# A change to a kernel

A Trainium2 kernel in raw Bass. Each change is traced through the code before it is run; then its result is given, and at the end why.

## The inputs

The reference program's inputs, by name, type and shape:

~~~text
x: float32 [32, 128, 128]
condB_deltat: float32 [32]
itok_B_0_6: int32 [32]
L0_cond_amplitudes: float32 [64]
L0_cond_frequencies: float32 [64]
L0_ffn_weight: float32 [128, 128]
L0_ffn_aux_weight1: float32 [128, 128]
L0_ffn_aux_weight2: float32 [128, 128]
L0_ffn_bias: float32 [128]
L1_cond_down_w: float32 [8, 128, 128]
L1_cond_down_b: float32 [8, 128]
L1_cond_up_w: float32 [8, 128, 128]
L1_cond_up_b: float32 [8, 128]
L1_cond_ln_g: float32 [8, 128]
L1_cond_ln_b: float32 [8, 128]
L1_ffn_Wr: float32 [8, 128]
L1_ffn_br: float32 [8]
L1_ffn_W1: float32 [8, 512, 128]
L1_ffn_b1: float32 [8, 512]
L1_ffn_W2: float32 [8, 128, 512]
L1_ffn_b2: float32 [8, 128]
~~~

## The kernel

This version passes the check below. Parts that the changes do not touch are left out, as marked.

~~~python
from contextlib import ExitStack
import concourse.bass as bass
from concourse import mybir
P = 128
BATCHES = 32
TOKENS = BATCHES * P
EXPERTS = 8
PROFILES = 8
FF = 512
CHUNKS = FF // P
GB = 4
GROUPS = BATCHES // GB
GN = GB * P
PART = 2 * GB
PITCH = TOKENS + P
# ... lines 16 to 21 stand in the diff
ID = 2 * P
NO_TOKEN = float(1 << 20)
CW = 260
# ... lines 25 to 35 left out
SP, PE, DVE = mybir.EngineType.SP, mybir.EngineType.PE, mybir.EngineType.DVE
ROUND = 1.5 * 2.0 ** 23
def adaln_moe(nc, xT, w0, bias0, waves, prof, cond, wr, br, w1, w2, b2, out):
    rows_d = nc.dram_tensor("expert_rows", (DUMMY + P, ROW), F32).ap()
    out_rows = out.rearrange("b s d -> (b s) d")
    with ExitStack() as ctx:
        def sb(name, shape, dt=F32):
            return ctx.enter_context(nc.sbuf_tensor(name, shape, dt))
        def sem(name):
            return ctx.enter_context(nc.semaphore(name))
# ... lines 46 to 57 left out
        ident = sb("ident", [P, P])
        swap = sb("swap", [P, P])
        before = sb("before", [P, P], BF16)
# ... lines 61 to 69 left out
        ang, turns, red, cosr, sin_t, cos_t, amp_t = (trig[:, i, :] for i in range(7))
        cs = sb("cs", [P, 2, BATCHES])
        rot_c = sb("rot_c", [P, 2, GB, P])
        rot = sb("rot", [P, 2, GB, P])
# ... lines 74 to 81 left out
        stats = sb("stats", [P, 2, GB, 6])
# ... lines 83 to 89 left out
        first = sb("first", [P, GB])
# ... lines 91 to 94 left out
        slot = sb("slot", [P, BATCHES], I32)
# ... lines 96 to 105 left out
        pastw = sb("pastw", [1, TILES, EXPERTS])
        tsum = sb("tsum", [1, TILES])
        esum = sb("esum", [1, TILES])
        pad_row = sb("pad_row", [1, EXPERTS], I32)
        tile_e = sb("tile_e", [1, TILES], I32)
        tile_r = sb("tile_r", [1, TILES], I32)
        rows = sb("rows", [P, 3, ROW])
        ids = sb("ids", [P, 6], I32)
        zero_i = sb("zero_i", [P, 1], I32)
        tileT = sb("tileT", [P, 3, P])
# ... lines 116 to 134 stand in the diff
        d_small = sem("d_small")
        d_x = [sem(f"d_x{g}") for g in range(GROUPS)]
        d_cond = [sem(f"d_cond{g}") for g in range(GROUPS)]
        d_experts = sem("d_experts")
        d_scatter = sem("d_scatter")
        d_late = sem("d_late")
# ... lines 141 to 147 stand in the diff
        s_wp = sem("s_wp")
        s_wpc = sem("s_wpc")
        s_chain = sem("s_chain")
        s_red = sem("s_red")
        s_amp = sem("s_amp")
        s_cs = sem("s_cs")
# ... lines 154 to 159 stand in the diff
        s_h = sem("s_h")
        s_tanh = sem("s_tanh")
        s_x1T = sem("s_x1T")
# ... lines 163 to 165 left out
        s_zc = sem("s_zc")
        s_y = sem("s_y")
        s_yc = sem("s_yc")
# ... lines 169 to 173 left out
        s_yhat = sem("s_yhat")
        s_nT = sem("s_nT")
        s_nTc = sem("s_nTc")
        s_nr = sem("s_nr")
        s_nrc = sem("s_nrc")
# ... lines 179 to 189 left out
        s_tiles = sem("s_tiles")
# ... lines 191 to 196 left out
        s_hloc = sem("s_hloc")
        s_hhic = sem("s_hhic")
        s_out = sem("s_out")
        s_res = sem("s_res")
        s_taken = sem("s_taken")
        s_resid = sem("s_resid")
        PICKS = 5
        N_CONST = 18
        N_ALL = N_CONST + 1
        block = ctx.enter_context(nc.Block(no_gpsimd_drain=True))
        def loaded(engine, table, first, high, n=3):
            at = slice(first, first + n) if isinstance(first, int) else bass.ds(first, n)
            return nc.values_load_multi_w_load_instructions(
                table[0:1, at], engines=(engine,), min_val=0, max_val=high,
# ... lines 211 to 221 stand in the diff
            sp.dma_start(prof_s[:, :], prof.rearrange("(a n) -> a n", a=1)).then_inc(d_prof, 16)
            sp.dma_start(x1T[:, 0, :], xT[:, 0:GN]).then_inc(d_x[0], 16)
            sp.dma_start(x1T[:, 1, :], xT[:, GN:2 * GN]).then_inc(d_x[1], 16)
            sp.wait_ge(d_prof, 16)
            for g in range(GROUPS):
                profiles = nc.values_load_multi_w_load_instructions(
                    prof_s[0:1, g * GB:(g + 1) * GB], engines=(SP,), min_val=0, max_val=PROFILES - 1)[1]
                for b, p in enumerate(profiles, g * GB):
# ... lines 230 to 233 left out
            sp.dma_start(w1_s[:, :, 0:EB], w1).then_inc(d_experts, 16)
            sp.dma_start(w1_s[:, :, EB:EW], b2.partition_broadcast(P)).then_inc(d_experts, 16)
            sp.dma_start(w2_s[:, :, :, :], w2).then_inc(d_experts, 16)
            def load_rows(k, r):
                sp.dma_start(rows[:, k, :], rows_d[bass.ds(r, P), :]).then_inc(d_rows[k], 16)
            sp.wait_ge(s_tiles, 1)
            starts = loaded(SP, tile_r, 0, DUMMY)
            sp.wait_ge(d_scatter, 16 * SOONER * GB)
            for t in range(3):
                load_rows(t, starts[t])
            def slot_free(tiles_done):
                sp.wait_ge(s_tT, tiles_done)
                sp.wait_ge(s_taken, tiles_done)
                sp.wait_ge(s_resid, tiles_done)
# ... lines 248 to 266 left out
            sp.wait_ge(s_tiles, 2)
            sp.wait_ge(d_late, 16 * (BATCHES - SOONER * GB))
# ... lines 269 to 272 left out
        def _(pool):
# ... lines 274 to 287 left out
            def amplitudes(part):
                at = slice(part * PART, (part + 1) * PART)
                pool.tensor_tensor(amp_t[:, at], amp_s.broadcast_to((P, PART)), delta_s[:, at], ALU.pow)\
                    .then_inc(s_amp, 1)
            def cos_part(g):
                pool.wait_ge(s_cs, 2 * (g * GB // PART + 1))
                if g >= 2:
                    pool.wait_ge(s_rot, GB * (g - 1))
                pool.tensor_tensor(rot_c[:, g % 2, :, :], ident[:, :].unsqueeze(1).broadcast_to((P, GB, P)),
                                   cs[:, 0, g * GB:(g + 1) * GB].unsqueeze(2).broadcast_to((P, GB, P)),
                                   ALU.mult).then_inc(s_rotc, 1)
# ... lines 299 to 302 left out
            def routing_constants():
                pool.affine_select(out=before[:, :], in_=before[:, :], compare_op=ALU.is_gt, fill=0.0, base=0,
                                   pattern=[[1, P]], channel_multiplier=-1).then_inc(s_const, 1)
                pool.memset(pad[:, ID:ID + 1].bitcast(I32), int(NO_TOKEN)).then_inc(s_const, 1)
                pool.iota(falling[:, :, :], pattern=[[0, GB], [-1, EXPERTS]], base=EXPERTS, channel_multiplier=0,
                          allow_small_or_imprecise_dtypes=True).then_inc(s_const, 1)
                pool.iota(area[:, :], pattern=[[PITCH, EXPERTS]], base=0, channel_multiplier=0,
                          allow_small_or_imprecise_dtypes=True).then_inc(s_const, 1)
                pool.iota(tau[:, :], pattern=[[1, TILES]], base=0, channel_multiplier=0,
                          allow_small_or_imprecise_dtypes=True).then_inc(s_const, 1)
                pool.iota(tau128[:, :], pattern=[[P, TILES]], base=0, channel_multiplier=0,
                          allow_small_or_imprecise_dtypes=True).then_inc(s_const, 1)
                pool.memset(payload[:, :, ID:ROW], 0.0).then_inc(s_const, 1)
                pool.memset(ones_8[:, :], 1.0).then_inc(s_const, 1)
                pool.memset(zero_i[:, :], 0).then_inc(s_const, 1)
                pool.wait_ge(s_const, N_CONST)
                pool.iota(payload[:, :, ID].bitcast(I32), pattern=[[P, BATCHES]], base=0, channel_multiplier=1)\
                    .then_inc(s_const, 1)
                pool.dma_start(rows_d[DUMMY:DUMMY + P, :], pad[:, :]).then_inc(d_dummy, 16)
            def add_x(g):
                pool.wait_ge(s_tanh, g + 1)
                pool.wait_ge(s_u, g + 1)
                pool.tensor_tensor(x1T[:, g, :], x1T[:, g, :], tanh_s[:, g % 2, :], ALU.add).then_inc(s_x1T, 1)
            def deviation(g):
                pool.wait_ge(s_var, g + 1)
                pool.tensor_tensor(rstd[:, g % 2, :], vareps[:, g % 2, :], neg_half[:, :], ALU.pow)\
                    .then_inc(s_rstd, 1)
            def scatter(g, batches=range(GB)):
                pool.wait_ge(s_slot, g + 1)
                pool.wait_ge(s_nrc, g + 1)
                pool.wait_ge(s_x1c, g + 1)
                pool.wait_ge(s_const, N_ALL)
                for b in (g * GB + i for i in batches):
                    pool.indirect_dma_start(
                        out=rows_d, out_offset=bass.IndirectOffsetOnAxis(ap=slot[:, b:b + 1], axis=0),
                        in_=payload[:, b, :], in_offset=None)\
                        .then_inc(d_scatter if g < SOONER else d_late, 16)
            last_token = pool.to_reg(TOKENS - 1)
            def take_ids(k, i, arrivals):
                pool.wait_ge(d_rows[k], arrivals)
                pool.tensor_tensor(ids[:, i:i + 1], rows[:, k, ID:ID + 1].bitcast(I32), zero_i[:, :], ALU.add)\
                    .then_inc(s_taken, 1)
            def store(k, i):
                pool.indirect_dma_start(
# ... lines 347 to 391 stand in the diff
            act.wait_ge(s_const, 6)
            nc.scalar.activation(warm[:, 0:1], neg_half[:, 0:1], ACT.Sin)
            act.dma_start(bias0_s[:, :], bias0.rearrange("(p a) -> p a", a=1)).then_inc(d_small, 16)
            act.dma_start(wr_s[:, :], wr).then_inc(d_small, 16)
            act.dma_start(br_s[:, :], br.partition_broadcast(P)).then_inc(d_small, 16)
            act.wait_ge(s_t1, 1)
            nc.scalar.activation(t1[:, :], ps_u[:, 0:P], ACT.Copy).then_inc(s_t1c, 1)
            act.wait_ge(s_wp, 1)
            nc.scalar.activation(wp[:, :], ps_h[:, 0:P], ACT.Copy).then_inc(s_wpc, 1)
            act.wait_ge(s_chain, 6)
# ... lines 402 to 407 stand in the diff
                    act.wait_ge(s_h, g - 1)
                nc.scalar.activation(u[:, g % 2, :], ps_u[:, :], ACT.Copy).then_inc(s_uc, 1)
            def tanh(g):
                act.wait_ge(s_h, g + 1)
                if g >= 2:
                    act.wait_ge(s_x1T, g - 1)
                nc.scalar.activation(tanh_s[:, g % 2, :], ps_h[:, :], ACT.Tanh, bias=bias0_s[:, 0:1])\
                    .then_inc(s_tanh, 1)
            def copy_x1(g):
                act.wait_ge(s_x1, g + 1)
                nc.scalar.activation(payload[:, g * GB:(g + 1) * GB, P:2 * P],
                                     ps_x1[:, :].rearrange("p (b d) -> p b d", b=GB), ACT.Copy).then_inc(s_x1c, 1)
            def relu_z(g):
                act.wait_ge(s_z, g + 1)
                if g >= 2:
                    act.wait_ge(s_y, g - 1)
                for b in range(g * GB, g * GB + GB):
                    op = nc.scalar.activation(zT[:, g % 2, cols(b)], ps_z[:, cols(b)], ACT.Relu,
                                              bias=cond_s[:, b, 2 * P:2 * P + 1])
                op.then_inc(s_zc, 1)
            def gain(g):
                act.wait_ge(s_nT, g + 1)
                if g >= 2:
                    act.wait_ge(s_log, g - 1)
                for b in range(g * GB, g * GB + GB):
                    op = nc.scalar.activation(xnT[:, g % 2, cols(b)], ps_n[:, cols(b)], ACT.Identity,
                                              scale=cond_s[:, b, 2 * P + 2:2 * P + 3],
                                              bias=cond_s[:, b, 2 * P + 3:2 * P + 4])
                op.then_inc(s_nTc, 1)
            def copy_xn(g):
                act.wait_ge(s_nr, g + 1)
                nc.scalar.activation(payload[:, g * GB:(g + 1) * GB, 0:P],
                                     ps_nr[:, :].rearrange("p (b d) -> p b d", b=GB), ACT.Copy).then_inc(s_nrc, 1)
            def copy_tile(k, tiles_done):
                act.wait_ge(s_tT, tiles_done)
                nc.scalar.activation(tileT[:, k, :], ps_t[:, k * P:(k + 1) * P], ACT.Copy).then_inc(s_tTc, 1)
            def relu_lo(k, tiles_done):
                act.wait_ge(s_hlo, tiles_done)
                for c in range(CHUNKS // 2):
                    op = nc.scalar.activation(hT[:, k, c * P:(c + 1) * P], ps_lo[:, c * P:(c + 1) * P],
# ... lines 448 to 465 stand in the diff
            relu_lo((TILES - 1) % 3, TILES)
        @block.tensor
        def _(pe):
            def keep_clock(bank_free, n):
                for _ in range(n):
                    nc.tensor.matmul(bank_free[:, 0:P], ones_b[:, :], ones_b[:, :], start=True, stop=True)
            pe.wait_ge(s_const, 6)
            keep_clock(ps_z, 24)
# ... lines 474 to 477 left out
            nc.tensor.matmul(ps_h[:, 0:P], w0_s[:, 0, :], t1[:, :], start=True, stop=True).then_inc(s_wp, 1)
            keep_clock(ps_z, 6)
            pe.wait_ge(s_wpc, 1)
            pe.wait_ge(s_const, 9)
            def mul_w(g):
# ... lines 483 to 491 left out
            def rotate(g):
                pe.wait_ge(s_uc, g + 1)
                pe.wait_ge(s_rot, GB * (g + 1))
                if g >= 1:
                    pe.wait_ge(s_tanh, g)
                for i in range(GB):
                    op = nc.tensor.matmul(ps_h[:, i * P:(i + 1) * P], u[:, g % 2, i * P:(i + 1) * P],
                                          rot[:, g % 2, i, :], start=True, stop=True)
                op.then_inc(s_h, 1)
            def turn_x1(g):
                pe.wait_ge(s_x1T, g + 1)
                if g >= 1:
                    pe.wait_ge(s_x1c, g)
                pe.wait_ge(s_uc, min(g + 2, GROUPS))
                for i in range(GB):
                    op = nc.tensor.transpose(ps_x1[:, i * P:(i + 1) * P], x1T[:, g, i * P:(i + 1) * P], ident[:, :])
                op.then_inc(s_x1, 1)
            def down(g):
                pe.wait_ge(d_cond[g], 16 * GB)
# ... lines 511 to 518 stand in the diff
                op.then_inc(s_z, 1)
            def up(g):
                pe.wait_ge(s_zc, g + 1)
                if g >= 1:
                    pe.wait_ge(s_yc, GB * g)
                for b in range(g * GB, g * GB + GB):
                    op = nc.tensor.matmul(ps_y[:, cols(b)], cond_s[:, b, P:2 * P], zT[:, g % 2, cols(b)],
                                          start=True, stop=True)
                op.then_inc(s_y, 1)
            def turn_y(g):
                pe.wait_ge(s_yc, GB * (g + 1))
                if g >= 2:
                    pe.wait_ge(s_yhat, g - 1)
                for i in range(GB):
                    op = nc.tensor.transpose(ps_yr[g % 2][:, i * P:(i + 1) * P], yT[:, g % 2, i * P:(i + 1) * P],
                                             ident[:, :])
                op.then_inc(s_yr, 1)
# ... lines 536 to 542 stand in the diff
                op.then_inc(s_nT, 1)
            def route(g):
                pe.wait_ge(s_nTc, g + 1)
                if g >= 1:
                    pe.wait_ge(s_slot, g)
                for i in range(GB):
# ... lines 549 to 557 stand in the diff
                op.then_inc(s_nr, 1)
            def prefix(g):
                pe.wait_ge(s_onehot, g + 1)
                pe.wait_ge(s_const, N_CONST)
# ... lines 562 to 574 left out
                if g in (SOONER - 1, GROUPS - 1):
                    pe.wait_ge(s_seen, g + 2)
                    op = nc.tensor.matmul(ps_cnt, ones_b[:, :], seen[:, (g + 1) % 2, :], start=True, stop=True,
                                          skip_group_check=True)
                op.then_inc(s_pre, 1)
# ... lines 580 to 585 stand in the diff
                for half, used, done in ((ps_lo, s_hloc, s_hlo), (ps_hi, s_hhic, s_hhi)):
                    if read is not None:
                        pe.wait_ge(used, read)
                    for c in range(CHUNKS // 2) if half is ps_lo else range(CHUNKS // 2, CHUNKS):
                        op = nc.tensor.matmul(half[:, c * P:(c + 1) * P], stage[:, k, c * P:(c + 1) * P],
                                              tileT[:, k, :], start=True, stop=True)
                    op.then_inc(done, 1)
            def output(k, e, tiles_ready, freed=None):
                pe.wait_ge(s_hloc, tiles_ready)
                pe.wait_ge(s_hhic, tiles_ready)
                if freed is not None:
                    pe.wait_ge(s_res, freed)
                for c in range(CHUNKS):
                    w2_e = w2_s[:, bass.ds(e, 1), c, :].rearrange("p a d -> p (a d)")
                    op = nc.tensor.matmul(ps_out[k][:, 0:P], hT[:, k, c * P:(c + 1) * P], w2_e,
# ... lines 601 to 637 stand in the diff
                        hidden((k + 1) % 3, j * 3 + (k + 2), j * 3 + (k + 1))
                        turn_tile((k + 2) % 3, j * 16 + (16 if k == 0 else 32))
# ... lines 640 to 646 stand in the diff
            hidden((TILES - 2) % 3, TILES - 1, TILES - 2)
            turn_tile((TILES - 1) % 3, 16 * (TILES // 3))
            output((TILES - 3) % 3, expert[0], TILES - 2, TILES - 5)
            hidden((TILES - 1) % 3, TILES, TILES - 1)
            output((TILES - 2) % 3, expert[1], TILES - 1, TILES - 4)
            output((TILES - 1) % 3, expert[2], TILES, TILES - 3)
        @block.vector
        def _(dve):
# ... lines 655 to 666 left out
            nc.vector.scalar_tensor_tensor(out=red, in0=turns, scalar=-TWO_PI_C, in1=ang,
                                           op0=ALU.mult, op1=ALU.add).then_inc(s_red, 1)
# ... lines 669 to 671 left out
            nc.vector.tensor_scalar(turns, red, -1.0, None, ALU.mult).then_inc(s_red, 1)
            dve.wait_ge(s_red, 3)
            nc.vector.tensor_tensor(ang, red, turns, ALU.max).then_inc(s_red, 1)
            dve.wait_ge(s_red, 4)
            nc.vector.tensor_scalar(cosr, ang, -1.0, 1.5707963267948966, ALU.mult, ALU.add).then_inc(s_chain, 1)
            dve.wait_ge(s_sin, 2)
            def tables(part):
                dve.wait_ge(s_amp, part + 1)
                for row, wave in enumerate((cos_t, sin_t)):
                    at = slice(part * PART, (part + 1) * PART)
                    nc.vector.tensor_tensor(cs[:, row, at], wave[:, at], amp_t[:, at], ALU.mult).then_inc(s_cs, 1)
            def build_rot(g, i):
# ... lines 684 to 691 stand in the diff
                b = g * GB + i
                nc.vector.scalar_tensor_tensor(out=rot[:, g % 2, i, :], in0=swap[:, :],
                                               scalar=cs[:, 1, b:b + 1], in1=rot_c[:, g % 2, i, :],
                                               op0=ALU.mult, op1=ALU.add).then_inc(s_rot, 1)
            def add_y(g, i):
# ... lines 697 to 702 left out
                nc.vector.scalar_tensor_tensor(out=yT[:, g % 2, cols(b)], in0=ps_y[:, cols(b)],
                                               scalar=cond_s[:, b, 2 * P + 1:2 * P + 2],
                                               in1=x1T[:, g, cols(b)], op0=ALU.add, op1=ALU.add).then_inc(s_yc, 1)
            def moments(g):
# ... lines 707 to 714 left out
            def add_eps(g):
                dve.wait_ge(s_mv, g + 1)
                nc.vector.tensor_scalar(vareps[:, g % 2, :], mv[:, g % 2, :, 1], EPS, None, ALU.add)\
                    .then_inc(s_var, 1)
            def normalise(g):
# ... lines 720 to 727 left out
                op.then_inc(s_yhat, 1)
            def wide(t):
                return t.unsqueeze(2).broadcast_to((P, GB, EXPERTS))
            def pick(g, part):
                if part == 0:
# ... lines 733 to 735 left out
                    nc.vector.tensor_tensor(logits[:, :, :], ps_log.rearrange("p (b e) -> p b e", b=GB),
                                            br_s[:, :].unsqueeze(1).broadcast_to((P, GB, EXPERTS)),
                                            ALU.add).then_inc(s_pick, 1)
# ... lines 739 to 754 left out
            def count(g, part):
# ... lines 756 to 763 left out
            def find_slot(g, part):
# ... lines 765 to 801 left out
            def sooner_tiles(part):
# ... lines 803 to 830 left out
                elif part == 6:
# ... lines 832 to 835 left out
                    nc.vector.tensor_tensor(tile_r[:, 0:SOON], tsum[:, 0:SOON], tau128[:, 0:SOON], ALU.add)\
                        .then_inc(s_tiles, 1)
            def later_tiles(part):
# ... lines 839 to 859 left out
                elif part == 8:
                    nc.vector.tensor_scalar(tile_r[:, SOON:TILES], tsum[:, 0:LATER], float(DUMMY), None, ALU.min)\
                        .then_inc(s_tiles, 1)
# ... lines 863 to 867 left out
            def stage_expert(k, e):
                nc.vector.tensor_scalar(stage[:, k, :], w1_s[:, bass.ds(e, 1), :].rearrange("p a f -> p (a f)"),
                                        1.0, None, ALU.mult).then_inc(s_stage, 1)
            def residual(k, arrivals, staged, freed=None):
                dve.wait_ge(d_rows[k], arrivals)
                dve.wait_ge(s_stage, staged)
                if freed is not None:
                    dve.wait_ge(s_res, freed)
                nc.vector.tensor_tensor(resid[:, k, :], rows[:, k, P:2 * P], stage[:, k, EB:EW], ALU.add)\
                    .then_inc(s_resid, 1)
            def relu_hi(k, tiles_done):
                dve.wait_ge(s_hhi, tiles_done)
                for c in range(CHUNKS // 2, CHUNKS):
# ... lines 881 to 931 stand in the diff
                between(0)
                if e is not None:
                    dve.wait_ge(s_hloc, t + 1)
                    dve.wait_ge(s_hhic, t + 1)
                    dve.wait_ge(s_resid, t + 1)
# ... lines 937 to 943 stand in the diff
            tables(0)
            dve.wait_ge(s_cs, 2)
            dve.wait_ge(s_const, 9)
            for i in range(GB):
                op = nc.vector.tensor_scalar(rot_c[:, 0, i, :], ident[:, :], cs[:, 0, i:i + 1], None, ALU.mult)
            op.then_inc(s_rotc0, 1)
            for i in range(GB):
# ... lines 951 to 998 stand in the diff
    from concourse import mybir as _mybir
    from concourse.bass_utils import run_bass_kernel_spmd as _run
    a = {k: np.asarray(v) for k, v in inputs.items()}
# ... lines 1002 to 1029 left out
~~~

## The check

Each version is built for the chip and then run in the instruction-level simulator with its race detector on. The run must end, and the outputs must be finite and agree with the reference within bounds. A version can fail by a data race, a semaphore race, a deadlock, NaN or inf, wrong values, a read of memory that it has not written, or a refusal by the build. The simulator fills memory that was never written with NaN and refuses most reads of bytes that still belong to an earlier tile. The race detector takes semaphore waits and drains, with what follows from them, as order. Queue order serves between TensorE's matmuls and transposes, except in the row-tile case below; on another engine it does not order a compute instruction's write after an earlier compute instruction's read, whatever the distance. It also counts as data races, when nothing orders them, two engines on one PSUM bank and 32-partition quadrant, reads included; two matmuls from different row tiles of one tiling mode into one bank and quadrant; and two Pool instructions in which different Q7 cores both read or both write the same 16 partitions, the cores being counted from each operand's start partition. A wait on an engine's compute instruction covers its earlier compute instructions. Most reads of SBUF or PSUM bytes last written under another tensor's name are refused, padding included.

## Change 1, to the kernel above

~~~diff
--- before.py
+++ after.py
@@ -16,6 +16,8 @@
 DUMMY = EXPERTS * PITCH
 TILES = TOKENS // P + EXPERTS - 1
 SOONER = 4
+OVERLAPPED = 5
+ACT_COS = 5
 SOON = SOONER * GB - EXPERTS + 1
 LATER = TILES - SOON
 ROW = 260
@@ -116,19 +118,19 @@
         stage = sb("stage", [P, 3, EW])
         hT = sb("hT", [P, 3, FF])
         resid = sb("resid", [P, 3, P])
-        res = sb("res", [P, 3, P])
+        res = sb("res", [P, 6, P])
         bank = [ctx.enter_context(nc.psum_tensor(f"bank{i}", [P, GN], F32)) for i in range(8)]
         ps_u, ps_h, ps_z, ps_y, ps_r = bank[0], bank[1], bank[2], bank[3], bank[7]
         ps_yr = (bank[4], bank[6])
         ps_n = bank[5]
-        ps_nr = ps_z
+        ps_nr = ps_n
         ps_x1 = ps_u
         ps_log = ps_r[:, 0:GB * EXPERTS]
         ps_pre = ps_r[:, 64:64 + GB * EXPERTS]
         ps_cnt = ps_r[:, 128:128 + EXPERTS]
-        ps_t = bank[3]
+        ps_t = bank[2]
         ps_lo, ps_hi = bank[0], bank[1]
-        ps_out = (bank[4], bank[6], bank[5])
+        ps_out = (bank[3], bank[4], bank[6])
         d_w0 = sem("d_w0")
         d_trig = sem("d_trig")
         d_prof = sem("d_prof")
@@ -141,7 +143,7 @@
         d_pads = sem("d_pads")
         d_dummy = sem("d_dummy")
         d_rows = [sem(f"d_rows{k}") for k in range(3)]
-        d_res = [sem(f"d_res{k}") for k in range(3)]
+        d_res = [sem(f"d_res{k}") for k in range(6)]
         s_const = sem("s_const")
         s_t1 = sem("s_t1")
         s_t1c = sem("s_t1c")
@@ -154,6 +156,7 @@
         s_sin = sem("s_sin")
         s_rotc0 = sem("s_rotc0")
         s_rotc = sem("s_rotc")
+        s_rotca = sem("s_rotca")
         s_rot = sem("s_rot")
         s_u = sem("s_u")
         s_uc = sem("s_uc")
@@ -211,11 +214,14 @@
                 skip_runtime_bounds_check_because="the table's values are in this range as they are made")[1]
         def cols(b):
             return slice(b % GB * P, b % GB * P + P)
-        def in_turn(lags):
-            for t in range(min(lags.values()), GROUPS + max(lags.values())):
-                for stage_name, lag in lags.items():
-                    if 0 <= t - lag < GROUPS:
-                        yield stage_name, t - lag
+        def in_turn(lags, tile_steps=()):
+            turns = [(g + lag, order, stage_name, g) for order, (stage_name, lag) in enumerate(lags.items())
+                     for g in range(GROUPS)]
+            turns += [(when, len(lags) + order, stage_name, t)
+                      for order, (stage_name, first, every, n) in enumerate(tile_steps)
+                      for t, when in ((t, first + every * t) for t in range(n))]
+            for _, _, stage_name, g in sorted(turns):
+                yield stage_name, g
         @block.sync
         def _(sp):
             sp.dma_start(waves_s[:, :], waves).then_inc(d_trig, 16)
@@ -347,45 +353,45 @@
                     out=out_rows, out_offset=bass.IndirectOffsetOnAxis(ap=ids[:, i:i + 1], axis=0),
                     in_=res[:, k, :], in_offset=None, bounds_check=last_token, oob_is_err=False)\
                     .then_inc(d_res[k], 16)
-            for stage_name, g in in_turn({"dev": 3, "cos": -2, "add": 0, "scatter": 5}):
-                if (stage_name, g) == ("scatter", GROUPS - 3):
-                    for t in range(3):
-                        take_ids(t, t, 16)
-                if stage_name == "cos" and g < 2 or stage_name == "scatter" and g > GROUPS - 3:
-                    continue
-                {"cos": cos_part, "add": add_x, "dev": deviation, "scatter": scatter}[stage_name](g)
-                if (stage_name, g) in (("add", 0), ("add", 1)):
-                    amplitudes(g + 2)
-                if (stage_name, g) == ("add", 2):
-                    routing_constants()
             def result_ready(t):
                 pool.wait_ge(s_res, t + 1)
                 pool.wait_ge(s_taken, t + 1)
-            take_ids(0, 3, 32)
-            scatter(GROUPS - 2, (0, 1))
-            result_ready(0)
-            store(0, 0)
-            scatter(GROUPS - 2, (2, 3))
-            take_ids(1, 4, 32)
-            result_ready(1)
-            store(1, 1)
-            take_ids(2, 5, 32)
-            scatter(GROUPS - 1)
-            result_ready(2)
-            store(2, 2)
-            with pool.Fori(0, (TILES - 6) // 6) as j:
+            def take_and_store(t):
+                take_ids((t + 3) % 3, (t + 3) % 6, 16 * ((t + 3) // 3 + 1))
+                result_ready(t)
+                store(t % 6, t % 6)
+            for stage_name, g in in_turn({"cos": -1.2, "add": 0.68, "dev": 1.82, "scatter0": 3.52, "scatter1": 3.96,
+                                          "scatter2": 4.13, "scatter3": 4.3},
+                                         (("take", 8.2, 0.01, 3), ("store", 9.15, 0.33, OVERLAPPED))):
+                if stage_name == "cos" and 2 <= g < ACT_COS:
+                    cos_part(g)
+                if stage_name == "add":
+                    add_x(g)
+                    if g < 2:
+                        amplitudes(g + 2)
+                    if g == 2:
+                        routing_constants()
+                if stage_name == "dev":
+                    deviation(g)
+                if stage_name.startswith("scatter"):
+                    scatter(g, (int(stage_name[-1]),))
+                if stage_name == "take":
+                    take_ids(g, g, 16)
+                if stage_name == "store":
+                    take_and_store(g)
+            for t in range(OVERLAPPED, 6):
+                take_and_store(t)
+            with pool.Fori(1, 6) as j:
                 for q in range(6):
-                    pool.wait_ge(s_res, j * 6 + (q + 4))
-                    pool.wait_ge(s_taken, j * 6 + (q + 6))
-                    take_ids(q % 3, q, j * 32 + 16 * (q // 3 + 3))
-                    store(q % 3, (q + 3) % 6)
-            for t in range(6 + (TILES - 6) // 6 * 6, TILES + 3):
-                result_ready(t - 3)
-                if t < TILES:
-                    take_ids(t % 3, t % 6, 16 * (t // 3 + 1))
-                store((t - 3) % 3, (t - 3) % 6)
-            for k in range(3):
-                pool.wait_ge(d_res[k], 16 * (TILES // 3))
+                    pool.wait_ge(s_res, j * 6 + (q + 1))
+                    pool.wait_ge(s_taken, j * 6 + (q + 1))
+                    take_ids(q % 3, (q + 3) % 6, j * 32 + 16 * (q // 3 + 2))
+                    store(q, q)
+            for t in range(36, TILES):
+                result_ready(t)
+                store(t % 6, t % 6)
+            for k in range(6):
+                pool.wait_ge(d_res[k], 16 * ((TILES - 1 - k) // 6 + 1))
         @block.scalar
         def _(act):
             act.dma_start(w0_s[:, :, :], w0).then_inc(d_w0, 16)
@@ -402,6 +408,13 @@
             nc.scalar.activation(sin_t, red, ACT.Sin).then_inc(s_sin, 1)
             nc.scalar.activation(cos_t, cosr, ACT.Sin).then_inc(s_sin, 1)
             nc.scalar.activation(warm[:, 1:2], cosr[:, 0:1], ACT.Tanh)
+            def cos_part(g):
+                act.wait_ge(s_cs, 2 * (g * GB // PART + 1))
+                act.wait_ge(s_rot, GB * (g - 1))
+                for i in range(GB):
+                    op = nc.scalar.activation(rot_c[:, g % 2, i, :], ident[:, :], ACT.Copy,
+                                              scale=cs[:, 0, g * GB + i:g * GB + i + 1])
+                op.then_inc(s_rotca, 1)
             def copy_u(g):
                 act.wait_ge(s_u, g + 1)
                 if g >= 2:
@@ -448,18 +461,28 @@
                                               ACT.Relu, bias=stage[:, k, FF + c:FF + c + 1])
                 op.then_inc(s_hloc, 1)
             act.wait_ge(d_small, 48)
-            for stage_name, g in in_turn({"u": 0, "gain": 4, "z": 1, "tanh": 0, "x1": 1, "xn": 4}):
-                if (stage_name, g) == ("xn", GROUPS - 2):
-                    copy_tile(0, 1)
-                    relu_lo(0, 1)
-                    copy_tile(1, 2)
-                if (stage_name, g) == ("xn", GROUPS - 1):
-                    relu_lo(1, 2)
-                    copy_tile(2, 3)
+            for stage_name, g in in_turn({"cos": -1.2, "u": 0.13, "tanh": 0.39, "gain": 2.4, "x1": 1.6, "xn": 2.7, "z": 0.96},
+                                         (("copy", 8.2, 0.33, OVERLAPPED + 1), ("relu", 8.51, 0.33, OVERLAPPED))):
+                if stage_name == "cos" and g >= ACT_COS:
+                    cos_part(g)
+                if stage_name == "u":
+                    copy_u(g)
+                if stage_name == "tanh":
+                    tanh(g)
+                if stage_name == "gain":
+                    gain(g)
+                if stage_name == "x1":
+                    copy_x1(g)
+                if stage_name == "xn":
+                    copy_xn(g)
                 if stage_name == "z":
                     act.wait_ge(d_cond[g], 16 * GB)
-                {"u": copy_u, "tanh": tanh, "x1": copy_x1, "z": relu_z, "gain": gain, "xn": copy_xn}[stage_name](g)
-            with act.Fori(0, TILES // 3 - 1) as j:
+                    relu_z(g)
+                if stage_name == "copy":
+                    copy_tile(g % 3, g + 1)
+                if stage_name == "relu":
+                    relu_lo(g % 3, g + 1)
+            with act.Fori(1, TILES // 3 - 1) as j:
                 for k in range(3):
                     relu_lo((k + 2) % 3, j * 3 + (k + 3))
                     copy_tile(k, j * 3 + (k + 4))
@@ -511,8 +534,6 @@
                 pe.wait_ge(s_x1T, g + 1)
                 if g >= 1:
                     pe.wait_ge(s_zc, g)
-                if g >= 4:
-                    pe.wait_ge(s_nrc, g - 3)
                 for b in range(g * GB, g * GB + GB):
                     op = nc.tensor.matmul(ps_z[:, cols(b)], cond_s[:, b, 0:P], x1T[:, g, cols(b)],
                                           start=True, stop=True)
@@ -536,7 +557,7 @@
             def turn_yhat(g):
                 pe.wait_ge(s_yhat, g + 1)
                 if g >= 1:
-                    pe.wait_ge(s_nTc, g)
+                    pe.wait_ge(s_nrc, g)
                 for i in range(GB):
                     op = nc.tensor.transpose(ps_n[:, i * P:(i + 1) * P], yhat[:, g % 2, i * P:(i + 1) * P],
                                              ident[:, :])
@@ -549,9 +570,6 @@
                     op = nc.tensor.matmul(ps_log[:, i * EXPERTS:(i + 1) * EXPERTS],
                                           xnT[:, g % 2, i * P:(i + 1) * P], wr_s[:, :], start=True, stop=True)
                 op.then_inc(s_log, 1)
-                pe.wait_ge(s_zc, min(g + 4, GROUPS))
-                if g >= 1:
-                    pe.wait_ge(s_nrc, g)
                 for i in range(GB):
                     op = nc.tensor.transpose(ps_nr[:, i * P:(i + 1) * P], xnT[:, g % 2, i * P:(i + 1) * P],
                                              ident[:, :])
@@ -580,6 +598,10 @@
             def turn_tile(k, arrivals):
                 pe.wait_ge(d_rows[k], arrivals)
                 nc.tensor.transpose(ps_t[:, k * P:(k + 1) * P], rows[:, k, 0:P], ident[:, :]).then_inc(s_tT, 1)
+            def first_tile():
+                pe.wait_ge(s_tiles, 1)
+                pe.wait_ge(s_zc, GROUPS)
+                turn_tile(0, 16)
             def hidden(k, tiles_ready, read=None):
                 pe.wait_ge(s_stage, tiles_ready)
                 pe.wait_ge(s_tTc, tiles_ready)
@@ -601,37 +623,48 @@
                                           start=(c == 0), stop=(c == CHUNKS - 1))
                 op.then_inc(s_out, 1)
             pe.wait_ge(d_small, 48)
-            idle = {("prefix", GROUPS - 4): ps_h, ("route", GROUPS - 3): ps_h, ("nT", GROUPS - 3): ps_h,
-                    ("route", GROUPS - 2): ps_h, ("nT", GROUPS - 2): ps_h, ("prefix", GROUPS - 2): ps_out[1],
-                    ("route", GROUPS - 1): ps_out[1]}
-            steps = {"u": mul_w, "up": up, "h": rotate, "prefix": prefix, "yr": turn_y, "x1": turn_x1, "z": down,
-                     "nT": turn_yhat, "route": route}
-            for stage_name, g in in_turn({"up": 2, "u": 0, "nT": 4, "z": 1, "prefix": 5, "h": 0, "x1": 1, "yr": 2,
-                                          "route": 4}):
-                if (stage_name, g) in idle:
-                    keep_clock(idle[stage_name, g], 12)
-                if (stage_name, g) == ("prefix", GROUPS - 3):
-                    pe.wait_ge(s_tiles, 1)
+            def tile_step(t):
+                if t == 0:
+                    pe.wait_ge(d_experts, 48)
                     pe.wait_ge(s_x1c, GROUPS)
-                    turn_tile(0, 16)
-                if (stage_name, g) == ("route", GROUPS - 2):
-                    expert = loaded(PE, tile_e, 0, EXPERTS - 1)
-                    pe.wait_ge(d_experts, 48)
-                    hidden(0, 1)
-                    turn_tile(1, 16)
-                if (stage_name, g) == ("route", GROUPS - 1):
-                    hidden(1, 2, 1)
-                    turn_tile(2, 16)
-                    output(0, expert[0], 1)
-                if (stage_name, g) != ("prefix", GROUPS - 1):
-                    steps[stage_name](g)
-            hidden(2, 3, 2)
-            turn_tile(0, 32)
-            output(1, expert[1], 2)
-            prefix(GROUPS - 1)
-            hidden(0, 4, 3)
-            turn_tile(1, 32)
-            output(2, expert[2], 3)
+                hidden(t % 3, t + 1, t if t else None)
+                turn_tile((t + 1) % 3, 16 * ((t + 1) // 3 + 1))
+                if t % 3 == 1:
+                    experts[:] = loaded(PE, tile_e, t - 1, EXPERTS - 1)
+                if t == 1:
+                    pe.wait_ge(s_yc, GB * GROUPS)
+                if t == 3:
+                    pe.wait_ge(s_yhat, GROUPS)
+                if t:
+                    output((t - 1) % 3, experts[(t - 1) % 3], t, t - 3 if t > 3 else None)
+            experts = [None] * 3
+            for stage_name, g in in_turn({"up": 1.14, "u": 0, "nT": 2.28, "z": 0.9, "prefix": 3.1, "h": 0.26, "x1": 1.5,
+                                          "yr": 1.55, "route": 2.56},
+                                         (("turn", 8.16, 1, 1), ("tile", 8.45, 0.33, OVERLAPPED))):
+                if stage_name == "up":
+                    up(g)
+                if stage_name == "u":
+                    mul_w(g)
+                if stage_name == "nT":
+                    turn_yhat(g)
+                if stage_name == "z":
+                    down(g)
+                if stage_name == "prefix":
+                    prefix(g)
+                if stage_name == "h":
+                    rotate(g)
+                if stage_name == "x1":
+                    turn_x1(g)
+                if stage_name == "yr":
+                    turn_y(g)
+                if stage_name == "route":
+                    route(g)
+                if stage_name == "turn":
+                    first_tile()
+                if stage_name == "tile":
+                    tile_step(g)
+            for t in range(OVERLAPPED, 7):
+                tile_step(t)
             def tiles_between(first, last):
                 with pe.Fori(first, last) as j:
                     for k in range(3):
@@ -640,7 +673,7 @@
                         if k == 0:
                             expert = loaded(PE, tile_e, j * 3, EXPERTS - 1)
                         output(k, expert[k], j * 3 + (k + 1), j * 3 + (k - 2))
-            tiles_between(1, SOON // 3)
+            tiles_between(2, SOON // 3)
             pe.wait_ge(s_experts, 1)
             tiles_between(SOON // 3, TILES // 3 - 1)
             expert = loaded(PE, tile_e, TILES - 3, EXPERTS - 1)
@@ -684,8 +717,10 @@
                 if i == 0:
                     if g == 0:
                         dve.wait_ge(s_rotc0, 1)
+                    elif g < ACT_COS:
+                        dve.wait_ge(s_rotc, g)
                     else:
-                        dve.wait_ge(s_rotc, g)
+                        dve.wait_ge(s_rotca, g - ACT_COS + 1)
                     dve.wait_ge(s_cs, 2 * (g * GB // PART + 1))
                     if g >= 2:
                         dve.wait_ge(s_h, g - 1)
@@ -881,51 +916,12 @@
                     op = nc.vector.tensor_scalar(hT[:, k, c * P:(c + 1) * P], ps_hi[:, c * P:(c + 1) * P],
                                                  stage[:, k, FF + c:FF + c + 1], 0.0, ALU.add, ALU.max)
                 op.then_inc(s_hhic, 1)
-            def front_step(t, between=lambda part: None):
-                routed, added, built, normed = t - 5, t - 2, t + 1, t - 3
-                routing, adding = 0 <= routed < GROUPS, 0 <= added < GROUPS
-                building, norming = 0 <= built < GROUPS, 0 <= normed < GROUPS
-                if norming:
-                    moments(normed)
-                if routing:
-                    if routed == 0:
-                        dve.wait_ge(s_const, N_CONST)
-                        dve.wait_ge(d_small, 48)
-                    pick(routed, 0)
-                if norming:
-                    add_eps(normed)
-                for part in range(1, 6):
-                    if routing:
-                        pick(routed, part)
-                    between(part - 1)
-                    if adding and part < 5:
-                        add_y(added, part - 1)
-                if t in (1, 2):
-                    tables(t + 1)
-                if building:
-                    build_rot(built, 0)
-                if routing:
-                    count(routed, 0)
-                between(5)
-                if building:
-                    build_rot(built, 1)
-                if routing:
-                    count(routed, 1)
-                between(6)
-                if building:
-                    build_rot(built, 2)
-                    build_rot(built, 3)
-                if routing and routed < GROUPS - 2:
-                    for part in range(3):
-                        find_slot(routed, part)
-                if norming:
-                    normalise(normed)
             def result(k, tiles_done, stored=None):
                 dve.wait_ge(s_out, tiles_done)
                 dve.wait_ge(s_resid, tiles_done)
                 if stored is not None:
                     dve.wait_ge(d_res[k], stored)
-                nc.vector.tensor_tensor(res[:, k, :], ps_out[k][:, 0:P], resid[:, k, :], ALU.add)\
+                nc.vector.tensor_tensor(res[:, k, :], ps_out[k % 3][:, 0:P], resid[:, k % 3, :], ALU.add)\
                     .then_inc(s_res, 1)
             def step(t, e, between=lambda i: None):
                 relu_hi(t % 3, t + 1)
@@ -937,7 +933,7 @@
                     stage_expert(t % 3, e)
                 between(1)
                 if t >= 1:
-                    result((t - 1) % 3, t, 16 * ((t - 1) // 3) if t > 3 else None)
+                    result((t - 1) % 6, t, 16 * ((t - 1) // 6) if t > 6 else None)
                 between(2)
                 if t + 1 < TILES:
                     residual((t + 1) % 3, 16 * ((t + 1) // 3 + 1), t + 2, t - 1 if t >= 2 else None)
@@ -951,48 +947,72 @@
                 build_rot(0, i)
             nc.vector.memset(seen[:, 0, :], 0.0).then_inc(s_seen, 1)
             tables(1)
-            for t in range(SOONER + 5):
-                front_step(t)
-            front_step(SOONER + 5, sooner_tiles)
-            dve.wait_ge(s_tiles, 1)
-            dve.wait_ge(d_experts, 48)
-            expert = loaded(DVE, tile_e, 0, EXPERTS - 1)
-            front_step(SOONER + 6, lambda part: stage_expert(part, expert[part]) if part < 3 else None)
-            expert = loaded(DVE, tile_e, 3, EXPERTS - 1)
-            residual(0, 16, 1)
-            step(0, expert[0])
-            front_step(GROUPS + 3)
-            for part in range(3):
-                find_slot(GROUPS - 2, part)
-            step(1, expert[1])
-            front_step(GROUPS + 4)
-            step(2, expert[2])
-            for part in range(3):
-                find_slot(GROUPS - 1, part)
+            expert = [None] * 6
+            lags = {"norm": 2.09, "add0": 1.28, "slot0": 3.3, "add1": 1.34, "slot1": 3.36, "add2": 1.4, "slot2": 3.42,
+                    "add3": 1.46, "stats": 1.56, "eps": 1.73, "pick0": 2.73, "rot0": -0.25, "pick1": 2.78,
+                    "rot1": -0.2, "pick2": 2.83, "rot2": -0.15, "pick3": 2.88, "rot3": -0.1, "pick4": 2.93,
+                    "pick5": 2.98, "count0": 3.03, "count1": 3.06}
+            for stage_name, g in in_turn(lags, (("soon", 6.52, 0.085, 7), ("stage", 7.7, 0.12, 3), ("resid", 8.47, 1, 1),
+                                                ("step", 8.66, 0.33, OVERLAPPED))):
+                if stage_name == "norm":
+                    normalise(g)
+                if stage_name.startswith("add"):
+                    add_y(g, int(stage_name[-1]))
+                if stage_name.startswith("slot"):
+                    find_slot(g, int(stage_name[-1]))
+                if stage_name == "stats":
+                    moments(g)
+                if stage_name == "eps":
+                    add_eps(g)
+                if stage_name == "pick0" and g == 0:
+                    dve.wait_ge(s_const, N_CONST)
+                    dve.wait_ge(d_small, 48)
+                if stage_name.startswith("pick"):
+                    pick(g, int(stage_name[-1]))
+                if stage_name == "rot0" and g in (2, 3):
+                    tables(g)
+                if stage_name.startswith("rot") and g:
+                    build_rot(g, int(stage_name[-1]))
+                if stage_name.startswith("count"):
+                    count(g, int(stage_name[-1]))
+                if stage_name == "soon":
+                    sooner_tiles(g)
+                if stage_name == "stage":
+                    if g == 0:
+                        dve.wait_ge(s_tiles, 1)
+                        dve.wait_ge(d_experts, 48)
+                        expert[:] = loaded(DVE, tile_e, 0, EXPERTS - 1, 6)
+                    stage_expert(g, expert[g])
+                if stage_name == "resid":
+                    residual(0, 16, 1)
+                if stage_name == "step":
+                    if g == 3:
+                        expert[:] = loaded(DVE, tile_e, 6, EXPERTS - 1) * 2
+                    step(g, expert[(g + 3) % 6])
             nc.vector.tensor_tensor(pad_row[:, :], ps_cnt[0:1, :], area[0:1, :], ALU.add).then_inc(s_padrow, 1)
-            for part in range(4):
+            for part in range(5):
                 later_tiles(part)
-            expert = loaded(DVE, tile_e, 6, EXPERTS - 1)
-            step(3, expert[0], lambda i: later_tiles(4 + i))
-            step(4, expert[1], lambda i: later_tiles(7 + i) if i < 2 else None)
-            step(5, expert[2], lambda i: later_tiles(9 + i) if i < 2 else None)
+            step(5, expert[2], lambda i: later_tiles(5 + i))
+            for part in range(8, 11):
+                later_tiles(part)
             dve.wait_ge(s_experts, 1)
             step(6, loaded(DVE, tile_e, 9, EXPERTS - 1)[0])
-            with dve.Fori(2, TILES // 3 - 2) as j:
-                for k in range(3):
-                    relu_hi((k + 1) % 3, j * 3 + (k + 2))
-                    if k == 0:
-                        expert = loaded(DVE, tile_e, j * 3 + 4, EXPERTS - 1)
-                    dve.wait_ge(s_hloc, j * 3 + (k + 2))
-                    dve.wait_ge(s_hhic, j * 3 + (k + 2))
-                    dve.wait_ge(s_resid, j * 3 + (k + 2))
-                    stage_expert((k + 1) % 3, expert[k])
-                    result(k, j * 3 + (k + 1), j * 16)
-                    residual((k + 2) % 3, j * 16 + (16 if k == 0 else 32), j * 3 + (k + 3), j * 3 + k)
-            last = loaded(DVE, tile_e, TILES - 3, EXPERTS - 1)[1:]
-            for t in range(TILES - 5, TILES):
-                step(t, last[t - TILES + 5] if t < TILES - 3 else None)
-            result((TILES - 1) % 3, TILES, 16 * ((TILES - 1) // 3))
+            with dve.Fori(1, 5) as j:
+                for k in range(6):
+                    relu_hi((k + 1) % 3, j * 6 + (k + 2))
+                    if k % 3 == 0:
+                        expert = loaded(DVE, tile_e, j * 6 + (k + 4), EXPERTS - 1)
+                    dve.wait_ge(s_hloc, j * 6 + (k + 2))
+                    dve.wait_ge(s_hhic, j * 6 + (k + 2))
+                    dve.wait_ge(s_resid, j * 6 + (k + 2))
+                    stage_expert((k + 1) % 3, expert[k % 3])
+                    result(k, j * 6 + (k + 1), j * 16)
+                    residual((k + 2) % 3, j * 32 + 16 * ((k + 2) // 3 + 1), j * 6 + (k + 3), j * 6 + k)
+            for t in range(31, TILES):
+                if t in (31, 34):
+                    last = loaded(DVE, tile_e, t + 3, EXPERTS - 1, min(3, TILES - t - 3))
+                step(t, last[(t - 31) % 3] if t < TILES - 3 else None)
+            result((TILES - 1) % 6, TILES, 16 * ((TILES - 1) // 6))
 def kernel(**inputs):
     import numpy as np
     import concourse.bacc as _bacc
~~~

### Trace

1. Hunks in order.
- OVERLAPPED=5 and ACT_COS=5 are new.
- `res` grows from 3 to 6 slots. `ps_nr` moves to bank 5, `ps_t` to bank 2, and `ps_out` to banks 3, 4, 6.
- `d_res` becomes six semaphores; `s_rotca` is added.
- `in_turn` takes fractional lags plus tile steps and sorts them by time.
- Pool: new order, `take_and_store`, `Fori(1, 6)`, tail 36..38, final waits on six semaphores.
- ACT: a `cos_part` writing `rot_c`, a new order with copy/relu tile steps, `Fori(1, 12)`.
- PE: `down` and `route` lose waits, `turn_yhat` waits on `s_nrc`; `first_tile`, `tile_step` and a new order are added; the loop starts at 2.
- DVE: `build_rot` picks `s_rotc` or `s_rotca`, `result` uses k up to 5, `front_step` gives way to a lag table, and a 6-wide loop replaces the 3-wide one.

2. Constants: GROUPS=32/4=8, TILES=32+7=39, SOON=16-8+1=9. `res` grows by 3*128*4=1536 bytes per partition. The printed lines cannot give the space total, and the growth is small.

3. Bank 5 is now shared by `ps_n` and `ps_nr`. Can the `route(g)` transposes overwrite what `gain(g)` still reads? `route` begins with `pe.wait_ge(s_nTc, g + 1)`, after `gain(g)`. The next `turn_yhat(g+1)` waits for `s_nrc` >= g+1, which is `copy_xn(g)`. For g=1 that is `s_nrc` >= 1, and for g=7 it is 7. PE places nT(g+1) at g+3.28, after route(g) at g+2.56; ACT places xn(g) at g+2.7, before gain(g+1) at g+3.4. The bank alternates cleanly.

4. Bank 2 is now `ps_z` then `ps_t`. Does `down` need its dropped `s_nrc` wait? `ps_nr` has left that bank, and `s_zc` >= g remains. `first_tile` waits for `s_zc` >= 8, so `relu_z(7)` has finished reading before the first tile transpose. Later `turn_tile(t+1)` calls follow `hidden(t)`, which waits for `s_tTc` >= t+1, so `copy_tile(t)` has read the bank. That closes.

5. `rot_c` from ACT: g=5,6,7 at times 3.8, 4.8, 5.8, waiting for `s_rot` >= 4(g-1). That is 16 for g=5, meaning `build_rot(3, 3)` has read the same slot (g%2=1). DVE waits for `s_rotca` >= 1, 2, 3 for g=5, 6, 7. For g=2..4, `s_rotc` >= 2, 3, 4 is requested. The Pool now does only cos 2, 3, 4, giving `s_rotc` 1, 2, 3. Where is the fourth, or the increment for g=1? The old code skipped g<2 too and asked for `s_rotc` >= g for g>=1, so another increment for g=1 must exist in left-out Pool lines (the passing run needs it). With it the values are 2, 3, 4, which agree. The scale operand is a per-partition [P, 1] pointer, which the Trainium skill's ScalarE page allows.

6. `res` slots: tile t stores with `d_res[t % 6]`. In the DVE loop with j=1, k=0, `result(0, 7, 16)` waits for the store of tile 0. With j=4, k=5, it is tile 29 with 64, the stores of tiles 5, 11, 17, 23. The last, `result(2, 39, 96)`, waits for tiles 2, 8, .., 32, six stores. The final Pool waits are 16*((38-k)//6+1): k=0 gives 7 (0, 6, .., 36), k=3 gives 6. These counts agree.

7. Bank 7: `route(4)` on PE at 6.56 waits for `s_nTc` >= 5 and `s_slot` >= 4. DVE places `sooner_tiles(0)` at 6.52, after slot2(3) at 6.42, and pick0(4) at 6.73. Formerly `pick(4, 0)` came before `sooner_tiles(0)`. If a `sooner_tiles` part reads `ps_cnt`, nothing printed orders that read against `route(4)`'s writes. Its operands are in left-out lines, so this remains open.

8. The new PE order around the overlap of tiles with the front. The table gives `"x1": 1.5`, so `turn_x1(7)` stands at 8.5. The tile steps are `("tile", 8.45, 0.33, OVERLAPPED)`, so `tile_step(0)` stands at 8.45, and "turn" at 8.16. `in_turn` sorts by the first tuple entry. The PE sequence near there is: turn at 8.16, nT(6) at 8.28, u(8) absent, up(7) at 8.14 (before turn), tile 0 at 8.45, x1(7) at 8.5, yr(7) at 8.55, route(6) at 8.56.

9. Question: does `tile_step(0)` need anything that `turn_x1(7)` produces? For t == 0 it does `pe.wait_ge(s_x1c, GROUPS)`, so `s_x1c` >= 8. The increment is in `copy_x1(g)`, one per group, on ACT; eight groups give exactly 8. `copy_x1(7)` first does `act.wait_ge(s_x1, 8)`. `s_x1` rises once per `turn_x1`, and by 8.45 PE has issued only `turn_x1(0)` to `turn_x1(6)` (the last at 7.5), so it stands at 7. The eighth increment is issued only after PE leaves the wait. PE waits for ACT, and ACT for a later instruction of PE's own queue. No other printed line increments `s_x1` or `s_x1c`.

10. The ACT side has the same inversion. `copy_x1(7)` is at 8.6; relu tile 0 is at 8.51, where `relu_lo(0, 1)` waits for `s_hlo` >= 1. That comes from `hidden(0, 1)` inside `tile_step(0)`, behind the `s_x1c` wait. So ACT stops at 8.51 before even reaching `copy_x1(7)`. In the old order x1 had lag 1, with group 7 at turn 8, and the wait `s_x1c` >= GROUPS came at prefix 5, turn 10, so it could be met.

11. Can the rest rescue it? `s_x1T` reaches 8 from Pool `add_x(7)` at 7.68, but the `turn_x1(7)` that it enables is an instruction that PE never reaches. The cycle holds on every timing. DVE then stops at `relu_hi` of step 0, waiting for `s_hhi`, and Pool at the first `result_ready`.

12. Weighing: the bank-7 question depends on unseen operands and would be a race; the bank 5, bank 2 and `res` rotations close. The PE wait for `s_x1c` >= 8 at 8.45, placed before `turn_x1(7)` at 8.5, cannot be met. The run is expected to stop in a deadlock.

Verdict before the run: it deadlocks (chance of passing: 3 in 100).

### Result

The version deadlocked.

~~~text
DeadlockException: Deadlock detected!
simulate(): machine quiescent with 27 timeline(s) still parked — deadlock:
  core 0 I-1342: parked on SemWait { wait: SyncWait { sync_type: semaphore, id: 185, ant_name: Some("s_hlo"), wait_mode: sem_ge_imm, wait_value: Some(1), wait_reg: None }, receive_overhead_ns: 8 }
  core 0 I-1935: parked on SemWait { wait: SyncWait { sync_type: semaphore, id: 154, ant_name: Some("s_x1c"), wait_mode: sem_ge_imm, wait_value: Some(8), wait_reg: None }, receive_overhead_ns: 12 }
  core 0 I-3181: parked on SemWait { wait: SyncWait { sync_type: semaphore, id: 159, ant_name: Some("s_yr"), wait_mode: sem_ge_imm, wait_value: Some(8), wait_reg: None }, receive_overhead_ns: 7 }
[cut]
~~~

## Trying a fix

Steps 9 and 10 found it: I-1935 is parked on `s_x1c` >= 8, I-1342 on `s_hlo` >= 1, and I-3181, waiting for `s_yr` >= 8, follows. Both `x1` lags must shrink, below 1.45 on PE and 1.51 on ACT; the bank-0 wait must stay.

~~~diff
--- before.py
+++ after.py
@@ -462,5 +462,5 @@
                 op.then_inc(s_hloc, 1)
             act.wait_ge(d_small, 48)
-            for stage_name, g in in_turn({"cos": -1.2, "u": 0.13, "tanh": 0.39, "gain": 2.4, "x1": 1.6, "xn": 2.7, "z": 0.96},
+            for stage_name, g in in_turn({"cos": -1.2, "u": 0.13, "tanh": 0.39, "gain": 2.4, "x1": 1.45, "xn": 2.7, "z": 0.96},
                                          (("copy", 8.2, 0.33, OVERLAPPED + 1), ("relu", 8.51, 0.33, OVERLAPPED))):
                 if stage_name == "cos" and g >= ACT_COS:
@@ -639,5 +639,5 @@
                     output((t - 1) % 3, experts[(t - 1) % 3], t, t - 3 if t > 3 else None)
             experts = [None] * 3
-            for stage_name, g in in_turn({"up": 1.14, "u": 0, "nT": 2.28, "z": 0.9, "prefix": 3.1, "h": 0.26, "x1": 1.5,
+            for stage_name, g in in_turn({"up": 1.14, "u": 0, "nT": 2.28, "z": 0.9, "prefix": 3.1, "h": 0.26, "x1": 1.4,
                                           "yr": 1.55, "route": 2.56},
                                          (("turn", 8.16, 1, 1), ("tile", 8.45, 0.33, OVERLAPPED))):
~~~

`turn_x1(7)` moves to 8.4, before tile 0 at 8.45, and `copy_x1(7)` to 8.45, before the relu at 8.51. Among the front stages neither order changes, and the later tile waits count out. Two faults may have been hidden: the bank-7 question of step 7, and `take_ids` refilling `ids` column (t + 3) % 6 with no printed wait for the store of tile t - 3. These keep the chance moderate. Chance of passing: 66 in 100.

The patched version failed with a data race.

~~~text
RaceCondition: Single-core race (core 0)
WRITE(ids) without proper synchronization with prior op READ(ids) that updates d_res0 to 16, but this WRITE only waited on d_res0 >= 0.
Prior Instruction I-979 :  PL DMACopy wait:S[s_taken]>=1 out=[dt.float32@out_0_set:[[128, 4096], [1, 128]]] in=[dt.float32@res_set:[[768, 128], [1, 128]], dt.int32@ids_set:[[6, 128], [1, 1]], R[Pool_val_4095_743]] queue=qPoolDynamic mode=Copy oob_is_err=False cce_op=AluOpType.bypass single_packet=False ant_dge_precooked=False  update:S[d_res0]+=16
Current Instruction I-1019 :  PL TensorTensor wait:S[d_rows0]>=48 out=[dt.int32@ids_set:[[6, 128], [1, 1]]] in=[dt.int32@rows_set+256:[[780, 128], [1, 1]], dt.int32@zero_i_set:[[1, 128], [1, 1]]] op=AluOpType.add  update:S[s_taken]++1
~~~

### A second try, on top of the first

The first fault is gone; another that the deadlock hid now shows. I-979 is the store of tile 0, a DMA still reading `ids` column 0; I-1019 is `take_ids` for tile 6 in `take_and_store(3)`, refilling that column after `d_rows0` >= 48 alone. With three `res` slots, the wait for `s_res` before a take of tile T covered `result` of T - 3, which had waited for the store of T - 6. With six slots, `result` waits for a store three tiles older, so that cover is lost. The refill for t + 3 must wait for the store of t - 3: `d_res[t - 3]` >= 16 for t = 3 to 5. The Pool loop slips alike: slot (q + 3) % 6 needs 16j for q < 3, else 16j + 16. Waits there keep the six-slot rotation.

~~~diff
--- before.py
+++ after.py
@@ -358,4 +358,6 @@
                 pool.wait_ge(s_taken, t + 1)
             def take_and_store(t):
+                if t >= 3:
+                    pool.wait_ge(d_res[t - 3], 16)
                 take_ids((t + 3) % 3, (t + 3) % 6, 16 * ((t + 3) // 3 + 1))
                 result_ready(t)
@@ -386,4 +388,5 @@
                     pool.wait_ge(s_res, j * 6 + (q + 1))
                     pool.wait_ge(s_taken, j * 6 + (q + 1))
+                    pool.wait_ge(d_res[(q + 3) % 6], j * 16 + 16 * (q // 3))
                     take_ids(q % 3, (q + 3) % 6, j * 32 + 16 * (q // 3 + 2))
                     store(q, q)
~~~

Each awaited store was issued three tiles earlier on Pool, so no cycle arises, and the next increment of the same semaphore is issued after the wait. At j = 1, q = 0 the wait is 16 for tile 3; at j = 5, q = 5 it is 96 for tile 32, the sixth store in slot 2. The tail takes nothing. A further fault may still show in the later tiles, whose left-out lines cannot be counted. Chance of passing: 82 in 100.

The patched version passed the check.

The pass confirms both repairs together; the wait in the Pool loop was never run alone, and nothing was run on a chip. The patch cures both faults and drops no wait; it gives up only a take of `ids` that overlapped the store of t - 3. "Both `x1` lags must shrink" is too strong: moving tile on PE, and both copy and relu on ACT, far enough later would also break this cycle (not run). Moving relu without copy would not: `copy_tile(1)` at 8.53 precedes `copy_x1(7)` at 8.6 and waits for `s_tT` >= 2, which `tile_step(0)` gives only after its wait for `s_x1c`. The check reports no other fault.

## Why change 1 failed

Two rules decide. A wait must not stand in its queue before an instruction on which its own increment depends, through whatever engines; the code gives it. The kernel before the change kept it, and shrinking either lag alone leaves a cycle (not run). A chip would hang too (not run): the Trainium skill's page on debugging hangs names unsatisfiable semaphore waits as a cause.

The second rule is the check's: Pool's queue does not order a compute instruction's write after the read by its earlier DMA. `result`'s wait on a three-slot rotation protected `ids` indirectly.

The trace in hindsight. The forecast was right; steps 9 and 10 decided it. Step 11 is false twice. "DVE then stops at `relu_hi` of step 0, waiting for `s_hhi`": the message has a wait for `s_yr` >= 8, and stats(7) at 8.56 precedes step 0 at 8.66. "Pool at the first `result_ready`": `deviation(7)` at 8.82 waits for `s_var` >= 8, which `add_eps(7)` at 8.73, behind that stop, never gives; the first store is at 9.15. Steps 5 and 7 rested on left-out lines. The patched version keeps the order questioned in step 7, so in the simulator that doubt is settled. Step 6 counted `res` slots but never tested reuse of `ids`, where the second fault lay.

To carry over. When a static interleave is reordered, compare the place of each wait with that of every instruction on the same queue on which its increment depends, and follow that dependence through every engine in the chain. Full-count waits near the last group are a good place to begin, but a wait for 1, such as that for `s_hlo` here, can close the cycle too. When a rotation is widened, look also for other buffers that its old waits protected.
